# A change to a kernel

A Trainium2 kernel in Tile for eight cores. Each change is traced through the code before it is run; then its result is given, and at the end why.

## The inputs

From the reference program:

~~~python
kernel_name = 'mk_conv_preact_d1_conv_nhwc384_r2_fe2ccc'
_drawn_inputs = setup_float32
def setup_float32(seed: int=0):
    np.random.seed(seed)
    _w = jnp.asarray
    def _rec_inputs():
        import jax
        import jax.numpy as jnp
        _gk = jax.random.key(0)
        x = -0.0001204 + 0.9999 * jax.random.normal(jax.random.fold_in(_gk, 1), (8, 56, 88, 192), jnp.float32)
        return x
    x = _rec_inputs()
    def _L0_conv_setup():
        import jax, jax.numpy as jnp
        import numpy as np
        WH, WW = (7, 11)
        NUM_HEADS = 8
        key = jax.random.key(0)
        ks = jax.random.split(key, 5)
        B, H, W, C = (8, 56, 88, 192)
        x = jax.random.normal(ks[0], (B, H, W, C), dtype=jnp.float32)
        s = 1.0 / np.sqrt(C)
        qkv_w = jax.random.normal(ks[1], (C, 3 * C), dtype=jnp.float32) * s
        qkv_b = jax.random.normal(ks[2], (3 * C,), dtype=jnp.float32) * 0.02
        proj_w = jax.random.normal(ks[3], (C, C), dtype=jnp.float32) * s
        proj_b = jax.random.normal(ks[4], (C,), dtype=jnp.float32) * 0.02
        return {'x': x, 'qkv_w': qkv_w, 'qkv_b': qkv_b, 'proj_w': proj_w, 'proj_b': proj_b}
    _L0_conv_all = _L0_conv_setup()
    _L0_conv_in = {k: v for k, v in _L0_conv_all.items() if k in ('qkv_w', 'qkv_b', 'proj_w', 'proj_b')}
    del _L0_conv_all
    return {'x': x, 'L0_conv_qkv_w': _L0_conv_in['qkv_w'], 'L0_conv_qkv_b': _L0_conv_in['qkv_b'], 'L0_conv_proj_w': _L0_conv_in['proj_w'], 'L0_conv_proj_b': _L0_conv_in['proj_b']}
def setup_float32(seed=0):
    import zlib
    import numpy as np
    out = dict(_drawn_inputs(seed))
    spreads = {}
    factors = {'L0_conv_qkv_b': 2.72, 'L0_conv_proj_b': 2.989}
    for name, (base, spread) in spreads.items():
        noise = np.random.default_rng([zlib.crc32(name.encode()), seed]).standard_normal(out[name].shape)
        drawn = base * np.exp(spread * noise) if base else spread * noise
        out[name] = jnp.asarray(drawn.astype(out[name].dtype))
    for name, factor in factors.items():
        out[name] = (out[name] * factor).astype(out[name].dtype)
    return out
def setup_inputs():
    return {k: jnp.asarray(v).astype(jnp.bfloat16) for k, v in setup_float32(0).items()}
~~~

## The kernel

This version passes the check below. Lines that stand in the diff are not repeated here, as marked.

~~~python
# ... lines 1 to 6 stand in the diff
from concourse.libnrt import (
    PhysicalAddress,
    get_dma_mask_from_physical,
    logical_to_physical_core_id,
)
F32 = mybir.dt.float32
BF = mybir.dt.bfloat16
I16 = mybir.dt.int16
ALU = mybir.AluOpType
ACTF = mybir.ActivationFunctionType
ENG = mybir.EngineType
H, W, C = 56, 88, 192
T = H * W
NU = 20
UP = [128] * 16 + [108, 128, 128, 52]
OFF = [2 * sum(UP[:u]) for u in range(NU)]
NH, HD = 8, 24
WT = 77
SCALE = 1.0 / math.sqrt(HD)
EPS = 1e-5
RANGE = 60
GROUPS = [(b, w0, nw) for b in range(8) for w0, nw in ((0, 3), (3, 3), (6, 2))]
KC = 96
UNITS_DONE = [2, 4, 7, 9, 12, 14, 17, 20]
def input_shard_spec():
    return {}
def load_image(nc, xn, xi):
    for u0, u1 in ((0, 2), (2, 6), (6, 10), (10, 14), (14, 16), (16, 17), (17, 19), (19, 20)):
        p = UP[u0]
        nc.sync.dma_start(
            out=xn[0:p, u0:u1, :],
            in_=xi[OFF[u0] : OFF[u0] + 2 * p * (u1 - u0), :].rearrange(
                "(u p j) c -> p u (j c)", p=p, j=2),
        )
def kernel(tc, ins, outs):
    nc = tc.nc
    x = ins["x"]
    xf = x[:, :, :, :].flatten().rearrange("(i t c) -> i t c", c=C, t=T)
    qkv_w, qkv_b = ins["L0_conv_qkv_w"], ins["L0_conv_qkv_b"]
    proj_w, proj_b = ins["L0_conv_proj_w"], ins["L0_conv_proj_b"]
    outf = outs[0][:, :, :, :].flatten().rearrange("(i t c) -> i t c", c=C, t=T)
    with tc.sbuf_pool(name="const", bufs=1) as cp:
        xn = cp.tile([128, NU, 2 * C], BF, name="xn")
        recv = cp.tile([128, 7, NU, 2 * C], BF, name="recv")
        xT = cp.tile([128, 2, T], BF, name="xT")
        outT = xT
        nc.scalar.preload_act_table_set("natural_log_exp_and_others")
        flags = cp.tile([128, 8, 2], I16, name="flags")
        mm = cp.tile([128, 2], I16, name="mm")
        rmax = cp.tile([128, 2, 3 * WT], I16, name="rmax")
        rmin = cp.tile([128, 2, 3 * WT], I16, name="rmin")
        nc.gpsimd.memset(flags[:], 127 << 7)
        nc.gpsimd.memset(rmax[:], 127 << 7)
# ... lines 60 to 70 stand in the diff
            out=ident[:], in_=ones[:], pattern=[[1, 128]], compare_op=ALU.is_equal,
            fill=0.0, base=0, channel_multiplier=-1,
# ... lines 73 to 89 stand in the diff
        nc.vector.memset(wv[:], 0.0)
        NV = 3
        vts = []
        for i in range(NV):
            v = cp.tile([WT, 3, NH, 32], BF, name=f"v{i}")
            nc.gpsimd.memset(v[:], 0.0)
# ... lines 96 to 127 stand in the diff
                for j in range(2):
                    fl = dict(start=u == 0 and j == 0, stop=u == NU - 1 and j == 1)
# ... lines 130 to 149 stand in the diff
            between("groups")
            nc.vector.tensor_tensor(out=var[:], in0=pe[:, :, 1], in1=musq[:], op=ALU.subtract)
            nc.vector.tensor_scalar(
                out=var[:], in0=var[:], scalar1=0.0, scalar2=EPS, op0=ALU.max, op1=ALU.add)
            nc.scalar.activation(out=lnv[:], in_=var[:], func=ACTF.Ln)
            nc.scalar.activation(out=rstd[:], in_=lnv[:], func=ACTF.Exp, scale=-0.5)
            nc.vector.tensor_scalar(
                out=muh[:, :, 0], in0=mu, scalar1=-1.0, scalar2=None, op0=ALU.mult)
            nc.vector.scalar_tensor_tensor(
                out=muh[:, :, 1], in0=mu, scalar=-1.0, in1=muh[:, :, 0],
                op0=ALU.mult, op1=ALU.subtract)
# ... lines 161 to 194 stand in the diff
            tc.sbuf_pool(name="work", bufs=2) as wk,
            contextlib.ExitStack() as sps,
        ):
            def bank():
                return psM.tile([128, 512], F32, name="item")
            warm = bank()
            for _ in range(26):
                nc.tensor.matmul(warm[:, 0:128], lhsT=ones[:], rhs=ones[:], start=True, stop=True)
            xTv = xT[:].rearrange("c k (b r w q) -> c k b w r q", b=8, r=7, w=8)
            xwv = xw[:].rearrange("c k (b w r q) -> c k b w r q", b=8, r=7, w=8)
# ... lines 205 to 225 stand in the diff
            def window_order(half, end):
                while copied[half] < 8 and 616 * (copied[half] + 1) <= end:
# ... lines 228 to 256 stand in the diff
                if ni <= 0:
                    return None
                vt = vts[g % NV]
                pi = psM.tile([128, 2, 256], F32, name="item")
                for i in range(ni):
                    w = 8 * b + w0 + i0 + i
                    for k in range(2):
                        nc.tensor.matmul(
                            pi[0:WT, i, 0:C], lhsT=xw[:, k, w * WT : (w + 1) * WT],
                            rhs=wv[:, k, :], start=k == 0, stop=k == 1)
                dst = vt[:, i0 : i0 + ni, :, 0:HD]
                src = pi[0:WT, 0:ni, 0:C].rearrange("p i (h d) -> p i h d", d=HD)
                if i0 == 0:
                    nc.vector.tensor_copy(out=dst, in_=src)
                    return None
                return lambda: cpy(out=dst, in_=src)
            def stage_s(g):
                b, w0, nw = groups[g]
                qk = qks.pop(g)
                pss = pssd[g] = [psS.tile([128, 2, 512], F32, name="S") for _ in range(2)]
                for a in range(2):
                    for w in range(nw):
                        ws = slice(w * WT, w * WT + WT)
                        o = (a * nw + w) * WT
                        for j in range(4):
                            rs = slice(32 * j, 32 * j + HD)
                            nc.tensor.matmul(
                                pss[j // 2][0:WT, j % 2, o : o + WT],
                                lhsT=qk[rs, 1, a, ws], rhs=qk[rs, 0, a, ws],
                                start=True, stop=True)
            def stage_exp(g):
                n2 = 2 * groups[g][2] * WT
                P = Ps[g] = wk.tile([WT, 4, 6 * WT], BF, name="P")
                pss = pssd.pop(g)
                for jj in range(2):
                    nc.scalar.activation(
                        out=P[:, 2 * jj : 2 * jj + 2, 0:n2], in_=pss[jj][0:WT, :, 0:n2],
                        func=ACTF.Exp, scale=SCALE)
            def stage_pv(g):
                b, w0, nw = groups[g]
                n2 = 2 * nw * WT
                P = Ps.pop(g)
                vt = vts[g % NV]
                if g < NG - 1:
                    num = nums[g] = psN.tile([128, 512], F32, name="num")
                    den = dens[g] = psM.tile([128, 512], F32, name="item")
                else:
                    last = psS.tile([128, 2, 512], F32, name="S")
                    num, den = nums[g], dens[g] = last[:, 0], last[:, 1]
                for j in range(4):
                    nc.tensor.matmul(
                        den[32 * j : 32 * j + 32, 0:n2], lhsT=ones[0:WT, 0:32],
                        rhs=P[:, j, 0:n2], start=True, stop=True)
                for a in range(2):
                    for w in range(nw):
                        o = (a * nw + w) * WT
                        for j in range(4):
                            nc.tensor.matmul(
                                num[32 * j : 32 * j + 32, o : o + WT],
                                lhsT=vt[:, w, 4 * a + j, :], rhs=P[:, j, o : o + WT],
                                start=True, stop=True)
            def stage_norm(g):
                b, w0, nw = groups[g]
                n = nw * WT
                num, den = nums.pop(g), dens.pop(g)
                lnd = wk.tile([128, 2 * 3 * WT], F32, name="lnd")
                nc.scalar.activation(out=lnd[:, 0 : 2 * n], in_=den[:, 0 : 2 * n], func=ACTF.Ln)
                rcp = xw[:, :, (8 * b + w0) * WT : (8 * b + w0 + nw) * WT]
                nc.scalar.activation(
                    out=rcp, in_=lnd[:, 0 : 2 * n].rearrange("p (a n) -> p a n", a=2),
                    func=ACTF.Exp, scale=-1.0)
                return lambda: stage_mult(g, num, rcp)
            def stage_mult(g, num, rcp):
                b, w0, nw = groups[g]
                n = nw * WT
                for a in range(2):
                    nc.vector.tensor_tensor(
                        out=oTw[:, a, b, w0 : w0 + nw],
                        in0=num[:, a * n : a * n + n].rearrange("p (w r q) -> p w r q", r=7, q=11),
                        in1=rcp[:, a].rearrange("p (w r q) -> p w r q", r=7, q=11),
                        op=ALU.mult)
                if w0 + nw == 8:
                    todo.extend(range(0 if b == 0 else UNITS_DONE[b - 1], UNITS_DONE[b]))
            def stage_proj():
                u = todo.pop(0)
                m = UP[u]
                pi = psM.tile([128, 2, 256], F32, name="item")
                for j in range(2):
                    for a in range(2):
                        nc.tensor.matmul(
                            pi[0:m, j, 0:C],
                            lhsT=outT[:, a, OFF[u] + j : OFF[u] + j + 2 * m - 1 : 2],
                            rhs=wpp[:, a, :], start=a == 0, stop=a == 1)
                xv = xn[0:m, u, :].rearrange("p (j c) -> p j c", j=2)
                nc.vector.tensor_tensor(out=xv, in0=pi[0:m, :, 0:C], in1=xv, op=ALU.add)
            dve, act = nc.vector.tensor_copy, nc.scalar.copy
            with tc.manual_schedule(engines={ENG.PE, ENG.Activation, ENG.DVE}):
                with tc.psum_pool(name="psT", bufs=4) as psT:
                    def tr(pair, half):
                        trans(pair, half, half + 1, psT.tile([128, 512], BF, name="pt"))
                    def ev(pair, half, cpy):
                        evac(pair, half, half + 1, cpy)
                    def between(step):
                        if step == "moments":
                            tr(0, 0)
                            tr(0, 1)
                        elif step == "sums":
                            ev(0, 0, act)
                            ev(0, 1, dve)
                        elif step == "groups":
                            tr(1, 0)
                            ev(1, 0, act)
                            tr(1, 1)
                            tr(2, 0)
                            tr(2, 1)
                        elif step == "std":
                            ev(1, 1, act)
                            tr(3, 0)
                            tr(3, 1)
                            ev(2, 0, act)
                            ev(2, 1, act)
                            ev(3, 0, act)
# ... lines 379 to 392 stand in the diff
                    for _ in range(n):
                        nc.tensor.matmul(
                            junk_bank[:], lhsT=ones[:], rhs=xn[:, 0:2, 0:256], start=True, stop=True)
                mult = None
                for g in range(NG + 1):
                    if g < NG:
                        stage_exp(g)
                    pair = left.pop(0) if left else None
                    if mult:
                        mult()
                        mult = None
                    if g + 1 < NG:
                        stage_qk(g + 1)
                    if pair:
                        trans(pair, 0, 2, psM.tile([128, 1024], BF, name="item"))
                        evac(pair, 0, 2, dve)
                    if g == NG - 1:
                        stage_proj()
                        keep_warm(2)
                    if g >= 1:
                        stage_pv(g - 1)
                        mult = stage_norm(g - 1)
                    late = None
                    if g + 1 < NG:
                        stage_v(g + 1, 0, 2)
                        late = stage_v(g + 1, 2, 1)
                    for _ in range(min(2 if g == NG - 2 else 1, len(todo))):
                        stage_proj()
                    if g + 1 < NG:
                        stage_s(g + 1)
                    if late:
                        late()
                keep_warm(4)
                mult()
                while todo:
                    stage_proj()
        def check_range(g):
            b, w0, nw = GROUPS[g]
            r = xw[:, :, (8 * b + w0) * WT : (8 * b + w0 + nw) * WT].bitcast(I16)
            for acc, op in ((rmax, ALU.max), (rmin, ALU.min)):
                av = acc[:, :, 0 : nw * WT]
                nc.gpsimd.tensor_tensor(out=av, in0=av, in1=r, op=op)
        def reduce_range():
            for k, (acc, op) in enumerate(((rmax, ALU.max), (rmin, ALU.min))):
                nc.vector.tensor_reduce(
                    out=mm[:, k : k + 1], in_=acc[:], axis=mybir.AxisListType.XY, op=op)
        events = []
        for b in range(8):
            u0 = UNITS_DONE[b - 1] if b else 0
            for i, u in enumerate(range(u0, UNITS_DONE[b])):
                events.append((3 * b + 4 + i * (1 if b < 6 else 0.3), "unit", u))
        events += [(g + 1.7, "range", g) for g in range(24)]
        events.sort()
        with tc.collective(
            replica_groups=[list(range(8))], shared_outs=[recv[:], flags[:]], sems=NU + 1
        ) as cc:
            for arm in tc.SwitchCoreId([ENG.Pool, ENG.SP, ENG.DVE], n=128):
                rank = arm.logical % 8
                phys = [logical_to_physical_core_id(arm.logical - rank + r) for r in range(8)]
                mask = [get_dma_mask_from_physical(p, phys[0]) for p in phys]
                pa = PhysicalAddress.from_phys(phys[0], node_id=arm.node_id_4)
                to0 = dict(pid=pa.pnc, routing_id=pa.rid, dma_engine_mask=mask[rank])
                arrivals = sum(bin(m).count("1") for m in mask[1:])
                if rank == 0:
                    cc.wait_entry_barrier(synchronizes=[recv[:], flags[:]])
                with tc.manual_schedule(engines={ENG.SP, ENG.Pool}):
                    for _, kind, i in events:
                        if kind == "range":
                            check_range(i)
                        elif rank:
                            cc.remote_dma(
                                recv[0 : UP[i], rank - 1, i, :], xn[0 : UP[i], i, :],
                                remote_sem=cc.sems[i], **to0)
                    reduce_range()
                    if rank:
                        cc.remote_dma(flags[:, rank - 1, :], mm[:], remote_sem=cc.sems[NU], **to0)
                        continue
                    nc.gpsimd.tensor_copy(out=flags[:, 7, :], in_=mm[:])
                    cc.wait_inc(cc.sems[NU], arrivals, acquire=[flags[:]])
                    def store(u, own):
                        m = UP[u]
                        ov = outf[:, OFF[u] : OFF[u] + 2 * m, :].rearrange(
                            "i (p j) c -> p i (j c)", j=2)
                        if own:
                            nc.sync.dma_start(out=ov[:, 0], in_=xn[0:m, u, :])
                        else:
                            cc.wait_inc(cc.sems[u], arrivals, acquire=[recv[:, :, u, :]])
                            nc.sync.dma_start(out=ov[:, 1:8], in_=recv[0:m, :, u, :])
                    last = UNITS_DONE[6]
                    for u in range(last):
                        store(u, True)
                        store(u, False)
                    for u in range(last, NU):
                        store(u, True)
                    for u in range(last, NU):
                        store(u, False)
        ok = cp.tile([128, 8, 2], BF, name="ok")
        cnt = cp.tile([1, 1], mybir.dt.int32, name="cnt")
        with tc.psum_pool(name="psF", bufs=1) as psF:
            nc.vector.tensor_scalar(
                out=ok[:, :, 0], in0=flags[:, :, 0], scalar1=float((127 + RANGE) << 7), scalar2=None,
                op0=ALU.is_le)
            nc.vector.tensor_scalar(
                out=ok[:, :, 1], in0=flags[:, :, 1], scalar1=float((127 - RANGE) << 7), scalar2=None,
                op0=ALU.is_ge)
            pf = psF.tile([1, 16], F32, name="pf")
            nc.tensor.matmul(
                pf[:], lhsT=ones[:, 0:1], rhs=ok[:].rearrange("p r k -> p (r k)"),
                start=True, stop=True)
            tot = cp.tile([1, 1], F32, name="tot")
            nc.vector.tensor_reduce(
                out=tot[:], in_=pf[:], axis=mybir.AxisListType.X, op=ALU.add)
            nc.vector.tensor_copy(out=cnt[:], in_=tot[:])
        n_ok = nc.values_load(cnt[0:1, 0:1], min_val=0, max_val=128 * 16)
        with tc.If(n_ok < 128 * 16):
            with (
                tc.psum_pool(name="slowS", bufs=1) as slS,
                tc.psum_pool(name="slowM", bufs=4) as slM,
                tc.sbuf_pool(name="slow", bufs=1) as sl,
# ... lines 512 to 524 stand in the diff
    v = sl.tile([WT, NH, HD], BF, name="sv")
    mx = sl.tile([WT, 4], F32, name="mx")
    sf = sl.tile([WT, 4, WT], F32, name="sf")
    p = sl.tile([WT, 4, WT], BF, name="sp")
    den = sl.tile([WT, 4], F32, name="sden")
# ... lines 530 to 543 stand in the diff
        for r in range(7):
# ... lines 545 to 555 stand in the diff
                for k in range(2):
# ... lines 557 to 565 stand in the diff
        nc.vector.tensor_copy(out=v[:], in_=pv.rearrange("p (h d) -> p h d", d=HD))
        for a in range(2):
            s = slS.tile([WT, 4, 512], F32, name="ss")
            for j in range(4):
                rs = slice(32 * j, 32 * j + 32)
                nc.tensor.matmul(
                    s[:, j, 0:WT], lhsT=qk[rs, 0, a, :], rhs=qk[rs, 1, a, :],
                    start=True, stop=True)
            nc.vector.tensor_reduce(
                out=mx[:], in_=s[:, :, 0:WT], axis=mybir.AxisListType.X, op=ALU.max)
            for j in range(4):
                nc.vector.tensor_scalar(
                    out=sf[:, j, :], in0=s[:, j, 0:WT], scalar1=mx[:, j : j + 1], scalar2=None,
                    op0=ALU.subtract)
            nc.scalar.activation(out=p[:], in_=sf[:], func=ACTF.Exp, scale=SCALE)
            nc.vector.tensor_reduce(
                out=den[:], in_=p[:], axis=mybir.AxisListType.X, op=ALU.add)
            nc.vector.reciprocal(out=rc[:], in_=den[:])
            pp = bank(BF)[0:WT, 0:512].rearrange("p (j n) -> p j n", j=4)
            for j in range(4):
                nc.tensor.transpose(pp[:, j, 0:WT], p[:, j, :], ident[0:WT, 0:WT])
            nc.vector.tensor_copy(out=pT[:], in_=pp[:, :, 0:WT])
            po = bank()[0:WT, 0:128].rearrange("p (j d) -> p j d", j=4)
            for j in range(4):
                nc.tensor.matmul(
                    po[:, j, 0:HD], lhsT=pT[:, j, :], rhs=v[:, 4 * a + j, :],
                    start=True, stop=True)
            for j in range(4):
                nc.vector.tensor_scalar(
                    out=o[:, 4 * a + j, :], in0=po[:, j, 0:HD], scalar1=rc[:, j : j + 1],
                    scalar2=None, op0=ALU.mult)
        pt = bank(BF)[0:KC, 0 : 2 * 128].rearrange("p (k n) -> p k n", k=2)
        of = o[:].rearrange("p h d -> p (h d)")
# ... lines 599 to 608 stand in the diff
                out=out[ds(im, 1), ds(b + r, 1), ds(w, 11), :].rearrange("i r q c -> (i r q) c"),
                in_=y[11 * r : 11 * r + 11, :])
# ... lines 611 to 616 stand in the diff
~~~

## The check

Each version is built for the chip and then run in the instruction-level simulator with its race detector on. The run must end, and the outputs must be finite and agree with the reference within bounds. A version can fail by a data race, a semaphore race, a deadlock, NaN or inf, wrong values, a read of memory that it has not written, or a refusal by the build. The simulator fills memory that was never written with NaN and refuses most reads of bytes that still belong to an earlier tile. Tile gives a tile its slot at its first write; tiles of one tag take their slots in the order in which the code first writes them, while other ready work may be reordered; a deadlock over slots is found when the kernel is built.

## Change 1, to the kernel above

~~~diff
--- before.py
+++ after.py
@@ -1,6 +1,5 @@
 import contextlib
 import math
-import numpy as np
 import concourse.bass as bass
 import concourse.tile as tile
 from concourse import mybir
@@ -60,11 +59,12 @@
         nc.gpsimd.memset(rmin[:], 127 << 7)
         for arm in tc.SwitchCoreId([ENG.SP], n=128):
             load_image(nc, xn, xf[arm.logical % 8])
-        wt = cp.tile([KC, 2, 3 * C], BF, name="wt")
-        nc.sync.dma_start(out=wt[:], in_=qkv_w[:, :].rearrange("(k p) n -> p k n", p=KC))
+        wt = cp.tile([128, 2, 3 * C], BF, name="wt")
+        for k in range(2):
+            nc.sync.dma_start(out=wt[:, k, :], in_=qkv_w[64 * k : 64 * k + 128, :])
         ones = cp.tile([128, 128], BF, name="ones")
         ident = cp.tile([128, 128], BF, name="ident")
-        mg = cp.tile([128, 2, 16, 6], F32, name="mg")
+        mg = cp.tile([128, 2, 32, 6], F32, name="mg")
         nc.vector.memset(ones[:], 1.0)
         nc.vector.memset(mg[:], 1.0 / (6 * T))
         nc.gpsimd.affine_select(
@@ -73,17 +73,14 @@
         )
         for k in range(2):
             nc.gpsimd.affine_select(
-                out=mg[:, k], in_=mg[:, k], pattern=[[-6, 16], [0, 6]], compare_op=ALU.is_ge,
-                fill=0.0, base=-32 * k, channel_multiplier=1,
+                out=mg[:, k], in_=mg[:, k], pattern=[[-6, 32], [0, 6]], compare_op=ALU.is_ge,
+                fill=0.0, base=64 * k, channel_multiplier=1,
             )
             nc.gpsimd.affine_select(
-                out=mg[:, k], in_=mg[:, k], pattern=[[6, 16], [0, 6]], compare_op=ALU.is_ge,
-                fill=0.0, base=5 + 32 * k, channel_multiplier=-1,
+                out=mg[:, k], in_=mg[:, k], pattern=[[6, 32], [0, 6]], compare_op=ALU.is_ge,
+                fill=0.0, base=5 - 64 * k, channel_multiplier=-1,
             )
         xw = cp.tile([128, 2, 64 * WT], BF, name="xw")
-        one2 = float(np.array([0x3F803F80], np.uint32).view(np.float32)[0])
-        for k in (1, 0):
-            nc.vector.memset(xw[KC:128, k, :].bitcast(F32), one2)
         wqk = cp.tile([128, 2, 16, 32], BF, name="wqk")
         wv = cp.tile([128, 2, C], BF, name="wv")
         nc.vector.memset(wqk[:], 0.0)
@@ -96,32 +93,41 @@
             nc.gpsimd.memset(v[:, :, :, HD : HD + 1], 1.0)
             vts.append(v)
         st = cp.tile([128, 2, 2], F32, name="st")
-        brow = cp.tile([128, 8, 32], BF, name="brow")
-        brv = cp.tile([128, C], BF, name="brv")
-        nc.vector.memset(brow[:], 0.0)
+        nc.vector.memset(st[:], 0.0)
+        bq = cp.tile([128, 2], BF, name="bq")
+        bv = cp.tile([KC, 2], BF, name="bv")
+        nc.vector.memset(bq[:], 0.0)
         wpp = cp.tile([128, 2, C], BF, name="wpp")
         nc.vector.memset(wpp[:], 0.0)
-        qb = qkv_b[:].rearrange("(o n) -> o n", o=1)
-        nc.gpsimd.dma_start(
-            out=brow[KC : KC + 1, :, 0:HD], in_=qb[:, 0:C].rearrange("o (h d) -> o h d", d=HD)
-        )
-        nc.gpsimd.dma_start(out=brv[KC : KC + 1, :], in_=qb[:, 2 * C :])
+        for j in range(4):
+            nc.gpsimd.dma_start(
+                out=bq[32 * j : 32 * j + HD, :],
+                in_=qkv_b[0:C].rearrange("(a h d) -> d h a", a=2, d=HD)[:, j, :])
+        nc.gpsimd.dma_start(out=bv[:], in_=qkv_b[2 * C :].rearrange("(k p) -> p k", p=KC))
         for h in range(NH):
             nc.sync.dma_start(
                 out=wpp[32 * (h % 4) : 32 * (h % 4) + HD, h // 4, :],
                 in_=proj_w[HD * h : HD * h + HD, :],
             )
+        wp0 = cp.tile([32, C], BF, name="wp0")
+        nc.vector.memset(wp0[:], 0.0)
+        nc.sync.dma_start(out=wp0[0:HD, :], in_=proj_w[0:HD, :])
         nc.sync.dma_start(
-            out=wpp[HD : HD + 1, 0, :], in_=proj_b[:].rearrange("(o n) -> o n", o=1)
+            out=wp0[HD : HD + 1, :], in_=proj_b[:].rearrange("(o n) -> o n", o=1)
         )
-        junk = cp.tile([128, 2, KC], F32, name="junk")
-        musq = cp.tile([KC, 2], F32, name="musq")
-        var = cp.tile([KC, 2], F32, name="var")
-        lnv = cp.tile([KC, 2], F32, name="lnv")
-        rstd = cp.tile([KC, 2], F32, name="rstd")
-        muh = cp.tile([KC, 2, 2], BF, name="muh")
+        wpn = cp.tile([KC, 2, C], BF, name="wpn")
+        nc.sync.dma_start(out=wpn[:], in_=proj_w[:, :].rearrange("(k p) n -> p k n", p=KC))
+        junk = cp.tile([128, 2, 128], F32, name="junk")
+        musq = cp.tile([128, 2], F32, name="musq")
+        var = cp.tile([128, 2], F32, name="var")
+        lnv = cp.tile([128, 2], F32, name="lnv")
+        rstd = cp.tile([128, 2], F32, name="rstd")
+        muh = cp.tile([128, 2, 2], BF, name="muh")
+        qbias = cp.tile([128, 2], F32, name="qbias")
+        bvs = cp.tile([KC, 2, 32], BF, name="bvs")
+        nc.vector.memset(bvs[:], 0.0)
         def normalize_weights(bank, extra_bank, between=lambda step: None):
-            g = [bank()[:, 0:KC], bank()[:, 0:KC]]
+            g = [bank()[:, 0:128], bank()[:, 0:64]]
             sm = [bank()[:, 0:1], extra_bank()[:, 0:1]]
             for u in range(NU):
                 n = UP[u]
@@ -130,20 +136,23 @@
                     for k in range(2):
                         xs = xn[0:n, u, j * C + 64 * k : j * C + 64 * k + 128]
                         nc.tensor.matmul(
-                            g[k], lhsT=xs, rhs=xs[:, 32 * k : 32 * k + KC], **fl)
+                            g[k], lhsT=xs, rhs=xs[:, 64 * k : 128], **fl)
                         nc.tensor.matmul(sm[k], lhsT=xs, rhs=ones[0:n, 0:1], **fl)
             between("moments")
-            pe = bank()[0:KC, 0:4].rearrange("p (k t) -> p k t", t=2)
+            pe = bank()[:, 0:4].rearrange("p (k t) -> p k t", t=2)
             for k in range(2):
-                nc.scalar.copy(out=st[:, k, 0:1], in_=sm[k])
+                nc.scalar.copy(out=st[64 * k :, k, 0:1], in_=sm[k][64 * k :])
             for k in range(2):
                 nc.vector.scalar_tensor_tensor(
-                    out=junk[:, k], in0=g[k], scalar=1.0,
-                    in1=ident[:, 32 * k : 32 * k + KC], op0=ALU.mult, op1=ALU.mult,
+                    out=junk[:, k, 64 * k :], in0=g[k], scalar=1.0,
+                    in1=ident[:, 64 * k :], op0=ALU.mult, op1=ALU.mult,
                     accum_out=st[:, k, 1:2])
-                nc.tensor.matmul(
-                    pe[:, k, :], lhsT=mg[:, k].rearrange("p g c -> p (g c)"), rhs=st[:, k, :],
-                    start=True, stop=True)
+            for o in range(2):
+                for k in range(2):
+                    nc.tensor.matmul(
+                        pe[:, o, :],
+                        lhsT=mg[:, k].rearrange("p g c -> p (g c)")[:, 64 * o : 64 * o + 128],
+                        rhs=st[:, k, :], start=k == 0, stop=k == 1)
             between("sums")
             mu = pe[:, :, 0]
             nc.scalar.activation(out=musq[:], in_=mu, func=ACTF.Square)
@@ -161,34 +170,37 @@
             between("std")
             def hd(ap):
                 return ap.rearrange("p (h d) -> p h d", d=HD)
-            nc.vector.tensor_scalar(
-                out=wqk[0:KC, 0, :, 0:HD], in0=hd(wt[:, 0, 0 : 2 * C]),
-                scalar1=rstd[:, 0:1], scalar2=None, op0=ALU.mult)
-            nc.vector.tensor_scalar(
-                out=wqk[0:KC, 1, :, 0:HD], in0=hd(wt[:, 1, 0 : 2 * C]),
-                scalar1=rstd[:, 1:2], scalar2=None, op0=ALU.mult)
             for k in range(2):
                 nc.vector.tensor_scalar(
-                    out=wv[0:KC, k, :], in0=wt[:, k, 2 * C :],
+                    out=wqk[:, k, :, 0:HD], in0=hd(wt[:, k, 0 : 2 * C]),
                     scalar1=rstd[:, k : k + 1], scalar2=None, op0=ALU.mult)
+            pq = bank()[:, 0:2]
+            for a in range(2):
+                for i, (k, hl) in enumerate(((0, 0), (0, 1), (1, 0), (1, 1))):
+                    nc.tensor.matmul(
+                        pq[:, a : a + 1],
+                        lhsT=wqk[64 * k :, k, 4 * a : 4 * a + 4, :].rearrange("p h d -> p (h d)"),
+                        rhs=muh[64 * k :, k, hl : hl + 1], start=i == 0, stop=i == 3)
             between("weights")
-            for wsc, nb, bsrc, k0 in ((wqk, 256, brow[:].rearrange("o h d -> o (h d)"), 0),
-                                      (wv, C, brv[:], 1)):
-                row = bank()
-                w2d = [
-                    (wsc[:, k].rearrange("p h d -> p (h d)") if k0 == 0 else wsc[:, k])[:, 0:nb]
-                    for k in range(2)
-                ]
-                orow = row[KC : KC + 1, 0:nb]
-                for k in range(2):
-                    for hl in range(2):
-                        nc.tensor.matmul(
-                            orow, lhsT=muh[:, k, hl : hl + 1], rhs=w2d[k][0:KC],
-                            start=k == 0 and hl == 0, stop=k == 1 and hl == 1)
-                nc.vector.tensor_tensor(
-                    out=w2d[1][KC : KC + 1], in0=orow, in1=bsrc[KC : KC + 1], op=ALU.add)
-                if k0 == 0:
-                    between("q bias")
+            nc.vector.tensor_tensor(out=qbias[:], in0=pq, in1=bq[:], op=ALU.add)
+            between("q bias")
+            for k in range(2):
+                nc.vector.tensor_scalar(
+                    out=wv[64 * k :, k, :], in0=wt[64 * k :, k, 2 * C :],
+                    scalar1=rstd[64 * k :, k : k + 1], scalar2=None, op0=ALU.mult)
+        def fold_v_bias(bank):
+            pb = bank()[0:KC, 0:2]
+            for i in range(2):
+                for n, (k, hl) in enumerate(((0, 0), (0, 1), (1, 0), (1, 1))):
+                    nc.tensor.matmul(
+                        pb[:, i : i + 1], lhsT=wv[:, k, KC * i : KC * i + KC],
+                        rhs=muh[:, k, hl : hl + 1], start=n == 0, stop=n == 3)
+            nc.vector.tensor_tensor(out=bvs[:, :, HD], in0=pb, in1=bv[:], op=ALU.add)
+            pr = bank()[0:32, 0:C]
+            for i in range(2):
+                nc.tensor.matmul(
+                    pr, lhsT=bvs[:, i, :], rhs=wpn[:, i, :], start=i == 0, stop=i == 1)
+            nc.vector.tensor_tensor(out=wpp[0:32, 0, :], in0=pr, in1=wp0[:], op=ALU.add)
         with (
             tc.psum_pool(name="psN", bufs=1) as psN,
             tc.psum_pool(name="psM", bufs=3) as psM,
@@ -205,21 +217,21 @@
             pts = {}
             copied = [0, 0]
             def trans(pair, h0, h1, tile_):
-                pt = tile_[0:KC].rearrange("c (h j t) -> c h j t", h=h1 - h0, j=2)
+                pt = tile_[:].rearrange("c (h j t) -> c h j t", h=h1 - h0, j=2)
                 pts[pair, h0] = pt
                 for half in range(h0, h1):
                     o = 0
                     for u in (2 * pair, 2 * pair + 1):
                         n = UP[u]
                         for j in range(2):
-                            xs = xn[0:n, u, j * C + KC * half : j * C + KC * half + KC]
+                            xs = xn[0:n, u, j * C + 64 * half : j * C + 64 * half + 128]
                             nc.tensor.transpose(
                                 pt[:, half - h0, j, o : o + n], xs, ident[0:n, 0:n])
                         o += n
             def evac(pair, h0, h1, cpy):
                 end = OFF[2 * pair + 1] + 2 * UP[2 * pair + 1]
                 n = (end - OFF[2 * pair]) // 2
-                cpy(out=xT[0:KC, h0:h1, OFF[2 * pair] : end].rearrange(
+                cpy(out=xT[:, h0:h1, OFF[2 * pair] : end].rearrange(
                     "c h (t j) -> c h j t", j=2), in_=pts.pop((pair, h0))[:, :, :, 0:n])
                 for half in range(h0, h1):
                     window_order(half, end)
@@ -228,29 +240,39 @@
                     b = copied[half]
                     for w0, w1 in ((0, 3), (3, 8)) if b == 0 else ((0, 8),):
                         nc.gpsimd.tensor_copy(
-                            out=xwv[0:KC, half, b, w0:w1], in_=xTv[0:KC, half, b, w0:w1])
+                            out=xwv[:, half, b, w0:w1], in_=xTv[:, half, b, w0:w1])
                     copied[half] += 1
             oTw = outT[:].rearrange("c k (b r w q) -> c k b w r q", b=8, r=7, w=8)
             groups = GROUPS
             NG = len(groups)
             qks, Ps, dens, nums, pssd, todo = {}, {}, {}, {}, {}, []
-            def stage_qk(g, ts=(0, 1), cpy=nc.vector.tensor_copy):
+            def stage_qk(g, k_copy=nc.vector.tensor_copy):
                 b, w0, nw = groups[g]
                 n = nw * WT
-                if g not in qks:
-                    qks[g] = wk.tile([128, 2, 2, 3 * WT], BF, name="qk")
-                qk = qks[g]
+                qk = qks[g] = wk.tile([128, 2, 2, 3 * WT], BF, name="qk")
                 tok = slice((8 * b + w0) * WT, (8 * b + w0 + nw) * WT)
-                for t in ts:
-                    pi = psM.tile([128, 2, 256], F32, name="item")
-                    for a in range(2):
-                        for k in range(2):
-                            h0 = 8 * t + 4 * a
-                            nc.tensor.matmul(
-                                pi[:, a, 0:n],
-                                lhsT=wqk[:, k, h0 : h0 + 4, :].rearrange("p h d -> p (h d)"),
-                                rhs=xw[:, k, tok], start=k == 0, stop=k == 1)
-                    cpy(out=qk[:, t, :, 0:n], in_=pi[:, :, 0:n])
+                pq, pk = [psM.tile([128, 2, 256], F32, name="item") for _ in range(2)]
+                lo, hi = slice(0, 64), slice(64, 128)
+                for a in range(2):
+                    for first, rows, k in (
+                        ((pq, 0), lo, 0), ((pk, 1), hi, 1),
+                        ((pk, 1), lo, 0), ((pq, 0), hi, 1),
+                        ((pq, 0), lo, 1), ((pk, 1), hi, 0),
+                    ):
+                        pi, t = first
+                        h0 = 8 * t + 4 * a
+                        step = (rows == lo and k == 0, rows == hi and k == 1)
+                        begin = step[0] if t == 0 else step[1]
+                        end = not any(step)
+                        nc.tensor.matmul(
+                            pi[:, a, 0:n],
+                            lhsT=wqk[rows, k, h0 : h0 + 4, :].rearrange("p h d -> p (h d)"),
+                            rhs=xw[rows, k, tok], start=begin, stop=end)
+                k_copy(out=qk[:, 1, :, 0:n], in_=pk[:, :, 0:n])
+                for a in range(2):
+                    nc.vector.tensor_scalar(
+                        out=qk[:, 0, a, 0:n], in0=pq[:, a, 0:n], scalar1=qbias[:, a : a + 1],
+                        scalar2=None, op0=ALU.add)
             def stage_v(g, i0, ni, cpy=nc.scalar.copy):
                 b, w0, nw = groups[g]
                 ni = min(ni, nw - i0)
@@ -379,14 +401,14 @@
                         elif step == "weights":
                             ev(3, 1, dve)
                         elif step == "q bias":
-                            stage_qk(0, (1,), act)
-                            stage_qk(0, (0,), dve)
+                            stage_qk(0, act)
                     normalize_weights(
                         bank, lambda: psN.tile([128, 512], F32, name="num"), between)
                 psS = sps.enter_context(tc.psum_pool(name="psS", bufs=2))
                 stage_s(0)
                 stage_v(0, 0, 2)
                 stage_v(0, 2, 1, dve)()
+                fold_v_bias(bank)
                 left = list(range(4, NU // 2))
                 def keep_warm(n):
                     junk_bank = bank()
@@ -512,13 +534,14 @@
             ):
                 slow_path(
                     tc, sl, slS, slM, ins, outs[0],
-                    dict(xn=xn, wqk=wqk, wv=wv, ident=ident, xf=xf), normalize_weights)
-def slow_path(tc, sl, slS, slM, ins, out, t, normalize_weights):
+                    dict(xn=xn, wqk=wqk, wv=wv, ident=ident, xf=xf, qbias=qbias, wpp=wpp, wpn=wpn),
+                    normalize_weights, fold_v_bias)
+def slow_path(tc, sl, slS, slM, ins, out, t, normalize_weights, fold_v_bias):
     nc = tc.nc
-    x, proj_w, proj_b = ins["x"], ins["L0_conv_proj_w"], ins["L0_conv_proj_b"]
-    wqk, wv, ident = t["wqk"], t["wv"], t["ident"]
+    x = ins["x"]
+    wqk, wv, ident, wpn = t["wqk"], t["wv"], t["ident"], t["wpn"]
     ds = bass.ds
-    wpn = sl.tile([128, 2, C], BF, name="wpn")
+    row = sl.tile([32, WT], BF, name="row")
     xwin = sl.tile([WT, C], BF, name="xwin")
     xt = sl.tile([128, 2, WT], BF, name="xt")
     qk = sl.tile([128, 2, 2, WT], BF, name="sqk")
@@ -530,14 +553,12 @@
     rc = sl.tile([WT, 4], F32, name="src")
     pT = sl.tile([WT, 4, WT], BF, name="spT")
     o = sl.tile([WT, NH, HD], BF, name="so")
-    oT = sl.tile([128, 2, WT], BF, name="soT")
+    oT = sl.tile([KC, 2, WT], BF, name="soT")
     y = sl.tile([WT, C], BF, name="sy")
-    nc.vector.memset(wpn[:], 0.0)
-    nc.vector.memset(xt[:], 1.0)
-    nc.vector.memset(oT[:], 1.0)
-    nc.sync.dma_start(out=wpn[0:KC], in_=proj_w[:, :].rearrange("(k p) n -> p k n", p=KC))
-    nc.sync.dma_start(
-        out=wpn[KC : KC + 1, 1, :], in_=proj_b[:].rearrange("(o n) -> o n", o=1))
+    nc.vector.memset(row[:], 1.0)
+    nc.gpsimd.affine_select(
+        out=row[:], in_=row[:], pattern=[[0, WT]], compare_op=ALU.is_equal,
+        fill=0.0, base=-HD, channel_multiplier=1)
     def bank(dt=F32):
         return slM.tile([128, 2048 // mybir.dt.size(dt)], dt, name="m")
     def window(im, b, w):
@@ -545,11 +566,11 @@
             nc.sync.dma_start(
                 out=xwin[11 * r : 11 * r + 11, :],
                 in_=x[ds(im, 1), ds(b + r, 1), ds(w, 11), :].rearrange("i r q c -> (i r q) c"))
-        pt = bank(BF)[0:KC, 0 : 2 * 128].rearrange("p (k n) -> p k n", k=2)
+        pt = bank(BF)[:, 0 : 2 * 128].rearrange("p (k n) -> p k n", k=2)
         for k in range(2):
             nc.tensor.transpose(
-                pt[:, k, 0:WT], xwin[:, KC * k : KC * k + KC], ident[0:WT, 0:WT])
-        nc.vector.tensor_copy(out=xt[0:KC], in_=pt[:, :, 0:WT])
+                pt[:, k, 0:WT], xwin[:, 64 * k : 64 * k + 128], ident[0:WT, 0:WT])
+        nc.vector.tensor_copy(out=xt[:], in_=pt[:, :, 0:WT])
         for i in range(2):
             pq = bank()[:, 0:256].rearrange("p (a n) -> p a n", a=2)
             for a in range(2):
@@ -557,9 +578,14 @@
                     h0 = 8 * i + 4 * a
                     nc.tensor.matmul(
                         pq[:, a, 0:WT],
-                        lhsT=wqk[:, k, h0 : h0 + 4, :].rearrange("p h d -> p (h d)"),
-                        rhs=xt[:, k, :], start=k == 0, stop=k == 1)
-            nc.vector.tensor_copy(out=qk[:, i], in_=pq[:, :, 0:WT])
+                        lhsT=wqk[64 * k :, k, h0 : h0 + 4, :].rearrange("p h d -> p (h d)"),
+                        rhs=xt[64 * k :, k, :], start=k == 0, stop=k == 1)
+                if i == 0:
+                    nc.vector.tensor_scalar(
+                        out=qk[:, i, a], in0=pq[:, a, 0:WT], scalar1=t["qbias"][:, a : a + 1],
+                        scalar2=None, op0=ALU.add)
+            if i == 1:
+                nc.vector.tensor_copy(out=qk[:, i], in_=pq[:, :, 0:WT])
         pv = bank()[0:WT, 0:C]
         for k in range(2):
             nc.tensor.matmul(pv, lhsT=xt[:, k, :], rhs=wv[:, k, :], start=k == 0, stop=k == 1)
@@ -599,10 +625,11 @@
         for k in range(2):
             nc.tensor.transpose(
                 pt[:, k, 0:WT], of[:, KC * k : KC * k + KC], ident[0:WT, 0:WT])
-        nc.vector.tensor_copy(out=oT[0:KC], in_=pt[:, :, 0:WT])
+        nc.vector.tensor_copy(out=oT[:], in_=pt[:, :, 0:WT])
         py = bank()[0:WT, 0:C]
         for k in range(2):
-            nc.tensor.matmul(py, lhsT=oT[:, k, :], rhs=wpn[:, k, :], start=k == 0, stop=k == 1)
+            nc.tensor.matmul(py, lhsT=oT[:, k, :], rhs=wpn[:, k, :], start=k == 0, stop=False)
+        nc.tensor.matmul(py, lhsT=row[:], rhs=t["wpp"][0:32, 0, :], start=False, stop=True)
         nc.vector.tensor_tensor(out=y[:], in0=py, in1=xwin[:], op=ALU.add)
         for r in range(7):
             nc.sync.dma_start(
@@ -611,6 +638,7 @@
     with tc.For_i(0, 8, 1) as im:
         load_image(nc, t["xn"], t["xf"][ds(im, 1)].rearrange("i t c -> (i t) c"))
         normalize_weights(bank, bank)
+        fold_v_bias(bank)
         with tc.For_i(0, H, 7) as b:
             with tc.For_i(0, W, 11) as w:
                 window(im, b, w)
~~~

### Trace

1. The diff, hunk by hunk.
- The numpy import goes.
- `wt` becomes 128 rows per half, so half 0 holds channels 0..127 and half 1 holds 64..191. `mg` grows to 32 groups, with new `affine_select` bases.
- The ones rows of `xw` go.
- `brow`/`brv` become `bq`, `bv`. New tiles are `wp0`, `wpn`, `qbias`, `bvs`; the statistics tiles become 128 rows.
- `normalize_weights`: new moment widths, a second loop for `pe`, a `pq` bank, and the bias rows replaced. `fold_v_bias` is new, with two `bank()` tiles.
- `trans`, `evac` and `window_order` move 128 rows.
- `stage_qk` takes two `"item"` tiles and 64-row matmuls.
- The callers and the slow path follow.

2. numpy: its only use was `one2 = float(np.array(...`, which is removed too. Closed.

3. Group matrix. For half k, partition p is channel 64k+p. The selects keep p + 64k - 6g >= 0 and 5 - 64k - p + 6g >= 0, that is 6g <= channel <= 6g+5. At k=1, p=64 the channel is 128 and g=21 (126..131). The columns `64 * o : 64 * o + 128` of 192 are the channels of half o. Correct.

4. Are channels 64..127 counted twice in the moments? `st` is memset to 0 and `nc.scalar.copy(out=st[64 * k :, k, 0:1], ...)` fills rows 64..127 only for k=1. For the squares, `g[1]` is 128 x 64 with columns channels 128..191; `ident[:, 64:]` picks p = 64+c, and rows 0..63 accumulate 0. Each channel counts once. The accumulation groups in `pe` run one after the other (o=0 complete before o=1 starts), so the second `start` clears only the bits of a finished sum.

5. Bank slots in the prologue, tag `"item"`, three slots, in the order of first writes: warm, g0, sm0, then g1 after warm, then `pe`, `pq` and `stage_qk`'s `pq` after the diagonal reads of g0 and g1 and sm0's copy, one each, and `pk` after the reads of `pe`. Every one of those reads is written earlier than the next first write. No cycle. `fold_v_bias` adds PE pb, DVE bvs, PE pr, DVE wpp: a straight chain.

6. Query bias. `bq[32 * j : 32 * j + HD, :]` receives `[:, j, :]` of "d h a", so column a holds head 4a+j, matching `wqk[:, k, 4 * a : 4 * a + 4, :]`. The normalization `pq` sums rows `64 * k :`, so it takes 128 + 64 channels, once each. `qbias` is written before `between("q bias")`. Rows without a bias are 0 from the memset and from zero columns of `wqk`.

7. Value path. `wv` rows 0..63 of half 1 stay 0 from the memset, so the unchanged full-row matmuls in `stage_v` count channels once. `bvs` is zero except column HD; `pr` is then zero except row 24, and `wp0` supplies head 0 and `proj_b`. Row 24 of `num` over `den` is 1 through the ones column of `v`. The fold is correct. It precedes every `stage_proj`.

8. NaN: do rows 96..127 of `xT` and `xw` have writers? `trans` gives 128 output partitions, `evac` writes `xT[:, h0:h1, ...]`, and `window_order` copies all rows for each of the eight b. All written.

9. Space: xn 15360, recv 107520, xT and xw 19712 each make 162304 bytes; the rest of `const` is about 17 KiB and `work` is 14784, near 194000 against about 208 KiB. Closed.

10. `stage_qk`, the arithmetic. For each a: pq lo k0 (channels 0..63, start), pk hi k1 (128..191, start), pk lo k0, pq hi k1, pq lo k1 (64..127, stop), pk hi k0 (64..127, stop). `begin = step[0] if t == 0 else step[1]` is true only for the first of each, and `end = not any(step)` only for the last. Sums and flags are right.

11. `stage_qk`, the banks. `pq` and `pk` are each [128, 2, 256] F32 = 2048 bytes, one bank. The lo matmuls occupy row groups 0..63 and the hi ones 64..127, so they are different row tiles of one mode. Both write all 128 output partitions and n = 231 (or 154) columns.
The first pair, pq lo and pk hi, is in different banks. Is the second pair safe against the first? Issue 2 is `((pk, 1), hi, 1)` and issue 3 is `((pk, 1), lo, 0)`: adjacent, same bank, same addresses, disjoint rows. Likewise issue 4 `((pq, 0), hi, 1)` and issue 5 `((pq, 0), lo, 1)`.

12. What orders issue 3 after issue 2? Issue 3 follows issue 1 on the same rows, which fixes it only against pq lo. Issue 2 starts a few ns after issue 1, so when issue 1's rows come free, issue 2 may still stream its last columns into the `pk` bank. The Trainium skill, in its page on PSUM, says that different row tiles may not access one bank at the same time and that software must synchronize them; it reports `PSUM_COLLISION` for two such writes at four or more fp32 columns. The TensorE page says matmuls start and complete in program order, but also that row tiles overlap about 4 ns apart, so that order does not keep the writes apart. No semaphore stands between: both are on PE, and dependencies between two PE instructions rest on queue order, which is not enough across row tiles.

13. The contrast in the same kernel: `stage_s` uses four row tiles and gives each j its own bank through `pss[j // 2][0:WT, j % 2, ...]`. The new code is the only place where disjoint row tiles share a bank. In `normalize_weights` and the slow path, k=0 uses rows 0..127 and k=1 uses 64..127, which overlap, so they cannot run side by side.

14. Slow path: `row` keeps 1.0 only on partition 24 and multiplies `wpp[0:32, 0]`, adding the folded bias once; `xt` and `oT` are fully written before use. Closed.

15. Weighing. Values, slots and initialisation hold. The single fault is the accumulation of `pk` and of `pq` from two row tiles with nothing but queue order, first met in `stage_qk(0, act)` and repeated for every group. A detector that follows row tiles reports it as a PSUM bank conflict; one that treats PE as a single ordered stream lets the version pass, and that is the main doubt. The forecast is a bank conflict in `stage_qk`.

Verdict before the run: it fails with a data race (chance of passing: 45 in 100).

### Result

The version failed with a data race.

~~~text
concourse.bass_interp.WorkerRaceCondition: Worker process crashed during simulation: 1 (exit code 1), 2 (exit code 1), 3 (exit code 1), 4 (exit code 1), 5 (exit code 1), 6 (exit code 1), 7 (exit code 1), 8 (exit code 1)
Worker 1 raised bass_rust.PsumBankConflict: PSUM bank conflict (core 0): PE WRITE(item_1486) and the earlier PE WRITE(item_1486) both use PSUM bank 2, partitions 0-31, and nothing orders them: the earlier instruction is PE instruction #460 and engine PE is only synchronized with PE instructions through #408. PSUM collision: two Tensor Engine matmuls from different row tiles (stationary operands at SBUF partitions 64 and 0, tiling mode 64x128) write the same PSUM bank quadrant (partitions 0-127 and 0-127) without ordering. The PE array runs different row tiles of one tiling mode concurrently; o [cut]
Prior Instruction I-1488 :  PE Matmult wait:S[Pool_88]>=17 out=[dt.float32@item_1486_set:[[512, 128], [1, 231]]] in=[dt.bfloat16@xw_1146_set+635712:[[9856, 64], [1, 231]], dt.bfloat16@wqk_1147_set+66304:[[1024, 64], [1, 128]]] start_tensor_calc=True stop_tensor_calc=False tile_size=(64, 128) tile_position=(64, 0) ldweights=False  layer=timed_kernel
Current Instruction I-1489 :  PE Matmult out=[dt.float32@item_1486_set:[[512, 128], [1, 231]]] in=[dt.bfloat16@xw_1146_set:[[9856, 64], [1, 231]], dt.bfloat16@wqk_1147_set+256:[[1024, 64], [1, 128]]] start_tensor_calc=False stop_tensor_calc=False tile_size=(64, 128) tile_position=(0, 0) ldweights=False  layer=timed_kernel
Prior Instruction Traceback:
File "kernel.py", line 405, in kernel
normalize_weights(
File "kernel.py", line 186, in normalize_weights
between("q bias")
File "kernel.py", line 404, in between
stage_qk(0, act)
File "kernel.py
~~~

## Trying a fix

Steps 11 and 12 found this: I-1488 is issue 2 (`pk`, `hi`, k 1, `start_tensor_calc=True`), I-1489 is issue 3 (`pk`, `lo`, k 0), both into item_1486, bank 2. Issues 4 and 5 repeat it in `pq`. Each bank needs overlapping row ranges.

~~~diff
--- before.py
+++ after.py
@@ -253,20 +253,15 @@
                 tok = slice((8 * b + w0) * WT, (8 * b + w0 + nw) * WT)
                 pq, pk = [psM.tile([128, 2, 256], F32, name="item") for _ in range(2)]
-                lo, hi = slice(0, 64), slice(64, 128)
+                lo, hi, full = slice(0, 64), slice(64, 128), slice(0, 128)
                 for a in range(2):
-                    for first, rows, k in (
-                        ((pq, 0), lo, 0), ((pk, 1), hi, 1),
-                        ((pk, 1), lo, 0), ((pq, 0), hi, 1),
-                        ((pq, 0), lo, 1), ((pk, 1), hi, 0),
+                    for pi, t, rows, k in (
+                        (pq, 0, full, 0), (pq, 0, hi, 1),
+                        (pk, 1, lo, 0), (pk, 1, full, 1),
                     ):
-                        pi, t = first
                         h0 = 8 * t + 4 * a
-                        step = (rows == lo and k == 0, rows == hi and k == 1)
-                        begin = step[0] if t == 0 else step[1]
-                        end = not any(step)
                         nc.tensor.matmul(
                             pi[:, a, 0:n],
                             lhsT=wqk[rows, k, h0 : h0 + 4, :].rearrange("p h d -> p (h d)"),
-                            rhs=xw[rows, k, tok], start=begin, stop=end)
+                            rhs=xw[rows, k, tok], start=k == 0, stop=k == 1)
                 k_copy(out=qk[:, 1, :, 0:n], in_=pk[:, :, 0:n])
                 for a in range(2):
~~~

`pq` now sums channels 0..127 and 128..191, `pk` 0..63 and 64..191, each once. In either bank every 64-row matmul meets only a 128-row one that shares its rows, while the disjoint `hi` and `lo` neighbours write different banks. Tiles and slots are unchanged. The `pq` of `normalize_weights` already mixed these modes in one bank without a report. A hidden fault in the later groups, the bias fold or the values remains the risk. Chance of passing: 85 in 100.

The patched version was refused by the build.

~~~text
(TensorTensor: I-3664)Source Kernel "test_kernel:timed_kernel"File "kernel.py",line 451 [ERROR] [NCC_EBIR039] Integer operation max with dtype int16 not supported on Pool engine - This operation/dtype combination is not supported on Pool engine. Bitwise ops (and, or, xor, not) are only supported on DVE for 32-bit integers. abs_value_int is a unary op and not valid for TensorTensor.
~~~

### A second try, on top of the first

The run shows no further sign of the first fault: no bank conflict is reported, and a refusal that the first patch did not write now shows. I-3664, a TensorTensor at line 451, is an integer max on int16 that the Pool engine does not support. That is `nc.gpsimd.tensor_tensor(out=av, in0=av, in1=r, op=op)` in `check_range`, whose `acc` is I16 and whose `r` is bitcast to I16; the patch moved it up five lines. Change 1 did not touch it either, so the line that set it off is an older one. The same statement issues the min. A repair needs an engine that compares int16 and must keep the comparison on the bits, which ranks NaN as too large. `reduce_range` already takes max and min of int16 on `nc.vector`, and DVE is among the engines of the switch.

~~~diff
--- before.py
+++ after.py
@@ -449,5 +449,5 @@
             for acc, op in ((rmax, ALU.max), (rmin, ALU.min)):
                 av = acc[:, :, 0 : nw * WT]
-                nc.gpsimd.tensor_tensor(out=av, in0=av, in1=r, op=op)
+                nc.vector.tensor_tensor(out=av, in0=av, in1=r, op=op)
         def reduce_range():
             for k, (acc, op) in enumerate(((rmax, ALU.max), (rmin, ALU.min))):
~~~

Every int16 value is exact in the fp32 arithmetic of DVE, so `rmax` and `rmin` keep their bits and the range test keeps its strength. Both SBUF inputs start at partition 0. Tile orders the memsets, the reads of `xw` and the reductions. DVE reaches the arms after its earlier work, on which nothing in the arms can block it. The remaining risk is another refusal by the build, or an int16 `tensor_tensor` that DVE also lacks. Chance of passing: 80 in 100.

The patched version passed the check.

The run confirms that full-row and overlapping half-row matmuls clear the conflict and that DVE takes the int16 max and min; the patched version was not run on a chip. The patch cures both. It gives up two of the three side-by-side pairs per `a`, and the overlap of Pool's range comparisons with DVE work. "ranks NaN as too large" holds only with the sign clear; otherwise `rmin` catches it.

## Why change 1 failed

The rule is in the Trainium skill's page on PSUM: different row tiles of one tiling mode may not write one bank × quadrant at once, and software must order them. Before the change, `stage_qk` contracted all 128 rows in every matmul, so each bank saw one row tile.

The fault is real on a chip too: that page measures error 1004 for such writes at four or more fp32 columns.

The second rule is the build's, as its message puts it: Pool takes no integer max on int16 in a TensorTensor. Nothing shown explains why the kernel before the change passed the check with the same line.

The trace in hindsight. The forecast of a bank conflict in `stage_qk` was right. Steps 11 and 12 decided it. Step 13 holds in the code shown: `stage_s` gives each j a bank of its own, and only `stage_qk` accumulated disjoint row tiles into one bank.

Step 15's doubt, a detector that "treats PE as a single ordered stream", is settled: it follows row tiles. The pair on `pq` (issues 4 and 5) has the same form, but the message shown does not name it; that it would be reported too is likely, not run.

No step looked at `check_range`, which the change left alone. The build's refusal of its int16 max showed only with the first patch, and the bank conflict is the one fault that the change brought in.

To carry over. When a change splits a matmul's contraction into disjoint row ranges, check that matmuls from disjoint row tiles of one tiling mode never write the same quadrant of one PSUM bank, accumulating or not, with only PE queue order between them.
